# Two mixture-of-experts layers with causal linear attention between them

A Trainium2 kernel in raw Bass, and a series of changes to it. Each change is traced through the code, then its result is given.

A Python planner writes one list of steps, and each engine's block runs its own subset of that list in order, with explicit semaphores between engines and a full and a free counter for each PSUM bank. Each expert layer normalises tokens in groups of four 128-row tiles, picks the two largest of eight router logits, scatters rows by expert into DRAM, and runs 71 slots of 128 rows whose results are scattered back by token and combined. The shared expert runs as numbered units: the tensor engine fills a bank, the scalar and vector engines form TH, the scalar engine rounds it to HH, and gpsimd or the vector engine writes the remainder HL. HH and HL rotate over three buffers guarded by s_dn, and TH over two guarded by low_done. Zones of one large SBUF tensor are reused between the expert, shared-expert and attention phases.

## The inputs

The reference program's inputs, by name, type and shape:

~~~text
L0_attn_x: float32 [4, 1024, 256]
L0_attn_Wq: float32 [256, 256]
L0_attn_Wk: float32 [256, 256]
L0_attn_Wv: float32 [256, 256]
L0_attn_Wg: float32 [256, 16]
L0_attn_bg: float32 [16]
L0_attn_Wo: float32 [256, 256]
L0_attn_bo: float32 [256]
L0_ffn_gate_w: float32 [8, 256]
L0_ffn_w_gate: float32 [8, 256, 176]
L0_ffn_w_up: float32 [8, 256, 176]
L0_ffn_w_down: float32 [8, 176, 256]
L0_ffn_shgate_w: float32 [256]
L0_ffn_shw_gate: float32 [256, 352]
L0_ffn_shw_up: float32 [256, 352]
L0_ffn_shw_down: float32 [352, 256]
~~~

## The kernel

This version passes the check below. Parts that the changes do not touch are left out, as marked.

~~~python
import concourse.bass as bass
from concourse import mybir
from collections import namedtuple
from contextlib import ExitStack
import numpy as np
F32 = mybir.dt.float32
F32R = mybir.dt.float32r
U32 = mybir.dt.uint32
I32 = mybir.dt.int32
ALU = mybir.AluOpType
ACT = mybir.ActivationFunctionType
AX = mybir.AxisListType
B, L, D = 4, 1024, 256
HEADS, DH = 16, 16
E, HE, HS = 8, 176, 352
P = 128
KD = D // P
GT = 4
GN = GT * P
NT = B * L // P
NG = NT // GT
CB = L // P
NR = E + 2
VW = DH + 2
QKV = 3 * D + HEADS
LN_EPS, DEN_EPS = 1e-5, 1e-6
BETA_MIN, BETA_MAX = 0.8, 0.9995
SLOTS = 2 * NT + E - 1
ROWS = B * L
ES = ROWS + P
RW = D + 2
PADS = 2 * E - 1
HALF = GN // 2
HJ = (P, P, HS - 2 * P)
REST = HE - P
DUP = 64
ROUND = 12582912.0
C_ID = 0
C_IOTA = C_ID + P
C_HALF = C_IOTA + P
C_FIRST = C_HALF + GT
C_CAUSAL = C_FIRST
C_ONES = C_CAUSAL + P
C_BLOCK = C_ONES + P
C_ROPE = C_BLOCK + 8 * VW
C_PAR = C_ROPE + CB * 16
C_TOK = C_PAR + 2
C_OWN = C_TOK + NT + PADS
C_EXP = C_OWN + GT
C_ROW = C_EXP + 2 * P
C_ALL = C_ROW + E
def constants():
    c = np.zeros((P, C_ALL), np.float32)
    p = np.arange(P)
    c[:, C_ID:C_ID + P] = np.eye(P)
    c[:, C_IOTA:C_IOTA + P] = np.arange(P)
    c[:, C_HALF:C_HALF + GT] = -0.5
    c[:, C_CAUSAL:C_CAUSAL + P] = p[:, None] <= p[None, :]
    c[:, C_ONES:C_ONES + P] = 1.0
    c[:, C_BLOCK:C_BLOCK + 8 * VW] = (p[:, None] // DH) == (np.arange(8 * VW)[None, :] // VW)
    half = DH // 2
    inv = (np.float32(1.0) / np.float32(10000.0) ** (np.arange(half, dtype=np.float32) / np.float32(half))).astype(np.float32)
    ang = (np.arange(L, dtype=np.float32)[:, None] * inv[None, :]).astype(np.float32)
    tab = np.concatenate([np.cos(ang), np.sin(ang)], 1).astype(np.float32)
    c[:, C_ROPE:C_ROPE + CB * 16] = tab.reshape(CB, P, 16).transpose(1, 0, 2).reshape(P, CB * 16)
    c[:, C_PAR] = (p // DH) % 2 == 0
    c[:, C_PAR + 1] = (p // DH) % 2 == 1
    c[:, C_TOK:C_TOK + NT + PADS] = 2 * (np.arange(NT + PADS)[None, :] * P + p[:, None])
    c[:, C_OWN:C_OWN + GT] = (p[:, None] // 32) == np.arange(GT)[None, :]
    c[:, C_ROW:C_ROW + E] = np.arange(E) * ES - 1
    for q in range(P):
        if q % 32 < HEADS:
            h = q % 32
            c[q, C_EXP + h * DH:C_EXP + (h + 1) * DH] = 1.0
    return c
def bc(ap, axis, n):
    v = ap.unsqueeze(axis)
    s = list(v.shape)
    s[axis] = n
    return v.broadcast_to(s)
Use = namedtuple("Use", "bank n full")
Norm = namedtuple("Norm", "kind g f slot before xn used")
RINGS = {"feed": dict(T=(0, 1, 2), GU=(3, 4, 5), PY=(6, 7)),
         "experts": dict(T=(0, 1, 2, 3, 4), G=(5, 6, 7)),
         "attend": dict(T=(5, 6, 7), O=(4,), W=(0,), D=(1,))}
AHEAD = 2
LAG = 3
SLOT_OF = ((0, 1, 2, 0, 1, 2, 0, 1), (0, 2, 1, 3, 4, 0, 2, 1))
A_SLOT = (0, 2)
YGD = 4
def getr(table, key):
    return table.setdefault(key, [])
class Plan:
    def __init__(self):
        self.steps, self.at, self.norms = [], {}, []
        self.uses, self.fulls = [0] * 8, [0] * 8
        self.turn = {}
        self.phase = "feed"
        self.slot_last = {}
        self.units, self.units_by, self.low, self.low_on = 0, {}, [], "pool"
        self.pending, self.unit_key, self.rs, self.xn_turn, self.xn_last = [], [], {}, {}, {}
        self.stage()
    def take(self, key, kind="T"):
        ring = RINGS[self.phase][kind]
        k = self.turn.get((self.phase, kind), 0)
        self.turn[self.phase, kind] = k + 1
        b = ring[k % len(ring)]
        self.at[key] = Use(b, self.uses[b], self.fulls[b])
        self.uses[b] += 1
        self.fulls[b] += kind not in ("PY", "O")
    def add(self, name, *a):
        self.steps.append((name, a))
# ... lines 113 to 120 left out
    def xt(self, r, k):
        self.take(("xt", r, k))
        self.add("xt", r, k)
        self.add("xt_low", r, k)
    def rout(self, r):
        self.take(("rout", r))
        self.add("rout", r)
        self.add("top", r)
    def before(self, f, g):
        r = getr(self.rs, (f, g))
        slot = SLOT_OF[f][g]
        return [lambda: (r.append(self.norm("F", g, f, slot, ("gu", f, g, 1, 2))), self.add("stats", r[0])),
                lambda: self.add("scale", r[0], 0), lambda: self.add("scale", r[0], 1)]
    def route(self, f, g):
        r = getr(self.rs, (f, g))
        return ([lambda: self.xt(r[0], 0), lambda: self.xt(r[0], 1), lambda: self.rout(r[0]), lambda: self.add("weights", r[0]),
                 lambda: (self.take(("rank", r[0])), self.add("rank", r[0])), lambda: self.add("place", r[0])]
                + [lambda c=c: self.add("scatter", r[0], c) for c in range(GT)])
    def shared(self, f, g):
        return [lambda hf=hf, j=j: self.unit(f, g, hf, j) for hf in range(2) for j in range(3)]
# ... lines 141 to 159 left out
    def flush(self):
        if self.pending:
            self.add("hidden", self.pending[-1][4], self.pending[-1][3])
        while self.pending:
            self.down()
    def table(self, f, between):
# ... lines 166 to 168 left out
        self.take(("count", f))
        self.add("count", f)
        self.low_on = "dve"
        for s in between[:1]:
            s()
        self.add("slots", f)
        for s in between[1:]:
            s()
        self.flush()
        self.low_on = "pool"
    def experts(self, f):
        self.phase = "experts"
        self.units_by[f] = self.units
        for j in range(4):
            self.add("fetch", f, j)
        self.xg(f, 0)
        self.xg(f, 1)
        for j in range(SLOTS + 3):
            if j < SLOTS:
                self.take(("g", f, j), "G")
                self.add("expert_up", f, j)
            if 0 <= j - 1 < SLOTS:
                self.take(("ht", f, j - 1))
                self.add("expert_turn", f, j - 1)
            if 0 <= j - 2 < SLOTS:
                self.take(("y", f, j - 2))
                self.add("expert_down", f, j - 2)
            if j + 2 < SLOTS:
                self.xg(f, j + 2)
            if j + 4 < SLOTS:
                self.add("fetch", f, j + 4)
    def xg(self, f, j):
        self.take(("xg", f, j))
        self.add("expert_x", f, j)
    def stage(self):
        self.add("load", 0)
        self.add("load", 1)
        pieces = list(range(NP))
        def prepare():
            if pieces:
                k = pieces.pop(0)
                self.add("split", k)
                if k + 2 < NP:
                    self.add("load", k + 2)
        head = [self.before(0, g) for g in range(3)]
        way = [self.route(0, g) for g in range(2)]
        for s in head[0] + head[1][:1]:
            s()
        prepare()
        for s in way[0][:2] + head[1][1:] + head[2][:1]:
            s()
        prepare()
        for s in way[0][2:] + way[1][:2] + head[2][1:] + way[1][2:5]:
            s()
        for g in range(NG - 2):
            self.feed(0, g, self.shared(0, g), prepare)
        while pieces:
            prepare()
        self.table(0, self.shared(0, NG - 2))
        self.experts(0)
        self.phase = "feed"
        self.attention(self.shared(0, NG - 1))
        self.phase = "feed"
        for g in range(NG - 2):
            self.feed(1, g, self.shared(1, g) if g < 3 else [], lambda: None)
        self.table(1, self.shared(1, 3))
        self.experts(1)
        self.phase = "feed"
        rest = [s for g in range(4, NG) for s in self.shared(1, g)]
        n = len(rest)
        done = 0
        for i in range(YGD - 1):
            self.add("collect", 1, i)
        for i in range(NT):
            if i + YGD - 1 < NT:
                self.add("collect", 1, i + YGD - 1)
            self.add("combine", 1, i)
            while done * NT < (i + 1) * n and done < n:
                rest[done]()
                done += 1
            if i % GT == GT - 1 and i // GT < 4:
                self.add("store", i // GT)
        self.flush()
        for g in range(4, NG):
            self.add("store", g)
    def feed(self, f, g, units, between):
        before = self.before(f, g + 3) if g + 3 < NG else [lambda: None] * 3
        route = self.route(f, g + 2) if g + 2 < NG else [lambda: None] * 10
# ... lines 257 to 264 left out
    def attention(self, fill):
        early, late, end = {}, {}, {}
        def put(where, tick, step):
            where.setdefault(tick, []).append(step)
# ... lines 269 to 312 left out
        put(late, NT + 1, route[1][4])
        fill = list(fill)
        self.low_on = "dve"
        for n in range(-10, NT + 2):
            if n == -2:
                for s in fill:
                    s()
                fill = []
                self.flush()
                self.low_on = "pool"
                self.phase = "attend"
            if fill:
                fill.pop(0)()
            self.chunk(n, early.get(n, []), late.get(n, []), end.get(n, []))
    def beta(self, r, g):
        self.take(("beta", g))
        self.add("beta", r, g)
    def decay(self, g):
        self.take(("decay", g))
        self.add("decay", g)
    def chunk(self, n, early, late, end):
        here, new, old = 0 <= n < NT, 0 <= n + AHEAD < NT, 0 <= n - 1 < NT
        if 0 <= n - 2 < NT:
# ... lines 336 to 385 left out
NP = 2 + E // 2 + E // 2 + KD
def run(plan, parts):
    for name, a in plan.steps:
        if name in parts:
            parts[name](*a)
def build(nc, x_d, wq_d, wk_d, wv_d, wg_d, bg_d, wo_d, bo_d, gw_d, eg_d, eu_d, ed_d, sgw_d, sg_d, su_d, sd_d, c_d, rows_d, y_d, out_d):
# ... lines 392 to 394 left out
    with ctx:
        def sb(name, shape, dt=F32):
            return ctx.enter_context(nc.sbuf_tensor(name, shape, dt))
        def sem(name):
            return ctx.enter_context(nc.semaphore(name))
        X = sb("X", [P, NT, D])
        CN = sb("CN", [P, C_ALL])
        SGU = [sb(f"SGU{k}", [P, 2, KD, HS], F32R) for k in "hl"]
        SD = [sb(f"SD{k}", [P, 3, D], F32R) for k in "hl"]
        EGU = [sb(f"EGU{k}", [P, E, KD, 2 * HE], F32R) for k in "hl"]
        ED = [sb(f"ED{k}", [P, E, D], F32R) for k in "hl"]
        ER = sb("ER", [P, E, D], F32R)
        WP = [sb(f"WP{k}", [P, KD, QKV], F32R) for k in "hl"]
        WO = sb("WO", [P, KD, D])
        R32 = sb("R32", [P, KD, NR])
        WR = sb("WR", [P, KD, 2 * NR], F32R)
        BO = sb("BO", [P, D])
        HBG = sb("HBG", [HEADS, 1])
        ST = sb("ST", [P, GT, 6])
        MV = sb("MV", [P, GT, 2])
        VE = sb("VE", [P, GT])
        NM = sb("NM", [P, GT])
        RS = sb("RS", [P, GT])
        NB = sb("NB", [P, GT])
        LG = sb("LG", [P, GT, NR])
        TOP = sb("TOP", [P, GT, 8])
        IDX = sb("IDX", [P, GT, 8], U32)
        TOPI = sb("TOPI", [P, 2, GT])
        GAP = sb("GAP", [P, GT])
        GTH = sb("GTH", [P, GT])
        SGT = sb("SGT", [P, GT])
        W12 = sb("W12", [P, 2, NT])
        SGC = sb("SGC", [P, NT])
        POSU = sb("POSU", [P, 2, NT], U32)
        POS = sb("POS", [P, 2, GT])
        EJ = sb("EJ", [P, SLOTS + 1])
        YIDX = sb("YIDX", [P, 8], U32)
        EID = sb("EID", [1, SLOTS + 1], I32)
        SRC = sb("SRC", [1, SLOTS + 1], I32)
        NEI = sb("NEI", [1, E], I32)
        SLOTW, ZN = 2 * KD * GN, 10 * KD * GN
        ZH = ZN + 3 * GT * RW
        ZT = ZH + 2 * GT * D
        SIZE = ZT + 1536 + 480
        with nc.sbuf_tensor("MEMR", [P, SIZE], F32R) as MEMR:
            pass
        MEM = sb("MEM", [P, SIZE])
        def zone(a, b):
            top = [a]
            def part(n, dt=F32):
                x = top[0]
                top[0] += n
                assert top[0] <= b, (top, b)
                return MEM[:, x:x + n] if dt == F32 else MEMR[:, x:x + n]
            return part
        part = zone(0, ZN)
        XT = [[part(KD * GN, F32R).rearrange("p (k n) -> p k n", k=KD) for _ in range(2)] for _ in range(5)]
        part = zone(ZN, ZH)
        XN = [part(GT * RW).rearrange("p (c d) -> p c d", c=GT) for _ in range(3)]
        part = zone(ZH, ZT)
        HH = [part(HALF, F32R) for _ in range(3)]
        HL = [part(HALF, F32R) for _ in range(3)]
        TH = [part(HALF) for _ in range(2)]
        part = zone(3 * SLOTW, ZN)
        STG = [part(1408) for _ in range(2)]
        part = zone(ZT, ZT + 1536)
        CMPE = part((SLOTS + 1) * E).rearrange("p (j e) -> p j e", e=E)
        TILES, CUM, LEAP = (part(E) for _ in range(3))
        SRCF = part(SLOTS + 1)[0:1, :]
        FILL = part(RW + PADS - 1)
        part = zone(ZT + 1536, SIZE)
        HOT = part(2 * GT * E).rearrange("p (k t e) -> p k t e", k=2, e=E)
        TMP = part(2 * GT * E).rearrange("p (k t e) -> p k t e", k=2, e=E)
        MX, PB = (part(GT * E).rearrange("p (t e) -> p t e", e=E) for _ in range(2))
        RUN = part((NT + 1) * E).rearrange("p (t e) -> p t e", e=E)
        part = zone(ZN, SIZE)
        XG = [part(RW) for _ in range(4)]
        YS = [part(D) for _ in range(3)]
        TE = [part(HE) for _ in range(2)]
        H = [part(2 * P) for _ in range(2)]
        XGR, HTR = ([[part(D, F32R).rearrange("p (k t) -> p k t", k=2) for _ in range(2)] for _ in range(2)] for _ in range(2))
# ... lines 476 to 478 left out
        RC, RT = part(2 * D), part(2 * D)
        QK = [part(2 * D) for _ in range(2)]
        VA = [part(HEADS * VW).rearrange("p (h d) -> p h d", d=VW) for _ in range(3)]
        YG1 = [part(2 * D) for _ in range(2)]
        part = zone(ZT, ZT + 1536)
        QT, KT = ([part(2 * P).rearrange("p (a t) -> p a t", a=2) for _ in range(2)] for _ in range(2))
        BT, DP = part(P), part(P)
        EN = part(GT)
        IDEC = [part(GT * HEADS).rearrange("p (c h) -> p c h", c=GT) for _ in range(2)]
        PT = [part(2 * GT).rearrange("p (a c) -> p a c", a=2) for _ in range(3)]
        DN, RD = part(HEADS), part(HEADS)
        part = zone(ZH - GT * RW, ZH)
        QM = [part(4 * P).rearrange("p (a o t) -> p a o t", a=2, o=2) for _ in range(2)]
        part = zone(SLOTW, 2 * SLOTW)
        AM = [part(8 * P).rearrange("p (b i t) -> p b i t", b=2, i=4) for _ in range(2)]
        part = zone(ZH, ZT)
        U = [part(16 * VW).rearrange("p (a n) -> p a n", a=2) for _ in range(B)]
        DS = part(16 * VW).rearrange("p (a n) -> p a n", a=2)
        Y = part(D).rearrange("p (h d) -> p h d", d=DH)
        YT = part(D).rearrange("p (k t) -> p k t", k=KD)
        PSA = ctx.enter_context(nc.psum_tensor("PSA", [P, 8 * 512], F32))
        PS = [PSA[:, k * 512:(k + 1) * 512] for k in range(8)]
        SCORES = PSA[:, 0:4 * 512].rearrange("p (b i t) -> p b i t", b=4, i=4)
        ident = CN[:, C_ID:C_ID + P]
        causal = CN[:, C_CAUSAL:C_CAUSAL + P]
        ones = CN[:, C_ONES:C_ONES + P]
        iota = CN[:, C_IOTA:C_IOTA + P]
        tok = CN[:, C_TOK:C_TOK + NT + PADS]
        rope = CN[:, C_ROPE:C_ROPE + CB * 16].rearrange("p (t c) -> p t c", c=16)
        block2 = bc(CN[:, C_BLOCK:C_BLOCK + 8 * VW], 1, 2)
        s_full = [sem(f"bank{k}_full") for k in range(8)]
        s_free = [sem(f"bank{k}_free") for k in range(8)]
        s_const, s_tables, s_small, s_bo, s_wo = (sem(n) for n in ("const_loaded", "tables_loaded", "router_loaded", "bo_loaded", "wo_loaded"))
        s_x = [sem(f"x{g}_loaded") for g in range(NG)]
        s_stage = [sem(f"stage{k}_loaded") for k in range(2)]
        s_whi = sem("weight_high")
        s_wlo = [sem(f"stage{k}_split") for k in range(2)]
# ... lines 516 to 534 left out
        def fresh(eng, key):
            u = at[key]
            if u.n > 0:
                eng.wait_ge(s_free[u.bank], u.n)
            return PS[u.bank]
        def ready(eng, key):
            u = at[key]
            eng.wait_ge(s_full[u.bank], u.full + 1)
            return PS[u.bank]
        def taken(eng, key):
            u = at[key]
            eng.wait_ge(s_free[u.bank], u.n + 1)
        def full(key):
            return s_full[at[key].bank]
        def free(key):
            return s_free[at[key].bank]
        def shaped(ap, like):
            s = like.shape
            if len(s) == 2:
# ... lines 554 to 599 left out
        def high_by(k):
            return sum(splits[:k])
        def low_by(k):
            return sum(splits[k % 2:k + 1:2])
        DVE_PIECES = (0, 1)
        def low_engine(k, i):
            return "dve" if k in DVE_PIECES or pieces[k][1][i][3] is ER else "pool"
        def stored(r, k):
            return 128 * sum(n.kind == "F" and n.xn == k for n in norms[:r])
        first_unit = min(i for i, k in enumerate(units) if k[1] == 1)
        def f_end(f):
            return 1 + max(i for i, n in enumerate(norms) if n.kind == "F" and n.f == f)
        norm_a = {n.g: i for i, n in enumerate(norms) if n.kind == "A"}
        def routed(r):
            return sum(n.kind == "F" for n in norms[:r])
        def lows(engine, m):
            return plan.low[:m].count(engine)
        def low_done(eng, m):
            eng.wait_ge(s_hl if plan.low[m] == "pool" else s_hv, lows(plan.low[m], m) + 1)
        def y_stores(f, k):
            per = len(range(k, SLOTS, 3))
            return 16 * per * (f + 1)
        @block.sync
        def _(sp):
            sp.dma_start(X[:, 0:GT, :], x_view[:, 0]).then_inc(s_x[0], 16)
            sp.dma_start(CN[:, 0:C_FIRST], c_d[:, 0:C_FIRST]).then_inc(s_const, 16)
            def load(k):
                if k >= 2:
                    sp.wait_ge(s_wlo[k % 2], low_by(k - 2))
                stage = STG[k % 2]
                for item in pieces[k][0]:
# ... lines 631 to 634 left out
                    else:
                        rows, a, b, t, src = item
                        dst = stage[0:rows, a:b]
                        if t:
                            dst = dst.rearrange("p (t n) -> p t n", t=t)
                    sp.dma_start(dst, src).then_inc(s_stage[k % 2], 16)
                g = k + 1
                if g < NG:
                    sp.dma_start(X[:, g * GT:(g + 1) * GT, :], x_view[:, g]).then_inc(s_x[g], 16)
                if k == 1:
                    sp.dma_start(CN[:, C_FIRST:C_ALL], c_d[:, C_FIRST:C_ALL]).then_inc(s_tables, 16)
                if k == NP - 1:
                    sp.dma_start(BO[:, :], bo_d.rearrange("(a n) -> a n", a=1).broadcast_to([P, D])).then_inc(s_bo, 16)
                    sp.dma_start(WO[:, :, :], wo_d.rearrange("(k p) n -> p k n", p=P)).then_inc(s_wo, 16)
            def slots(f):
                sp.wait_ge(s_blank, f + 1)
                for w in range(E - 1):
                    sp.dma_start(rows_d[f][E * ES + w * P:E * ES + (w + 1) * P, :], FILL[:, E + w:E + w + RW]).then_inc(s_fill, 16)
                sp.wait_ge(s_ends, f + 1)
                ends = [sp.value_load(NEI[0:1, e:e + 1], min_val=e * ES, max_val=e * ES + ROWS) for e in range(E)]
                for e, end in enumerate(ends):
                    sp.dma_start(rows_d[f][bass.ds(end, P), :], FILL[:, e:e + RW]).then_inc(s_fill, 16)
            def fetch(f, j):
                if j == 0:
                    sp.wait_ge(s_slots, f + 1)
                    sp.wait_ge(s_fill, 16 * PADS * (f + 1))
                    for k in range(3):
                        sp.wait_ge(s_xst[k], stored(f_end(f), k))
                    sp.wait_ge(s_dn, plan.units_by[f])
                    for k in range(KD):
                        taken(sp, ("xt", f_end(f) - 1, k))
                if j >= 4:
                    ready(sp, ("xg", f, j - 4))
                    sp.wait_ge(s_yidx, f * SLOTS + j - 3)
                row = sp.value_load(SRC[0:1, j:j + 1], min_val=0, max_val=E * ES + (E - 2) * P)
                sp.dma_start(XG[j % 4], rows_d[f][bass.ds(row, P), :]).then_inc(s_fetch[j % 4], 16)
            def collect(f, i):
                if i == 0 and f == 1:
                    for k in range(3):
                        sp.wait_ge(s_ys[k], y_stores(1, k))
                if i == 0 and f == 0:
                    for k in range(3):
                        sp.wait_ge(s_ys[k], y_stores(0, k))
                ring = len(s_yg[f])
                if i >= ring:
                    sp.wait_ge(s_cmb, NT * f + i - ring + 1)
                sp.dma_start((YG1, YG2)[f][i % ring], y_view[f][:, i, :]).then_inc(s_yg[f][i % ring], 16)
            def store(g):
                sp.wait_ge(s_out, g + 1)
                sp.dma_start(o_view[:, g], X[:, g * GT:(g + 1) * GT, :]).then_inc(s_store, 16)
            run(plan, {"load": load, "slots": slots, "fetch": fetch, "collect": collect, "store": store})
            sp.wait_ge(s_store, 16 * NG)
        @block.gpsimd
        def _(pool):
            pool.wait_ge(s_prep, 1)
            with nc.allow_non_contiguous_dma("router columns"):
# ... lines 691 to 693 left out
                pool.dma_start(HBG[:, :], bg_d.rearrange("(p a) -> p a", a=1)).then_inc(s_small, 16)
            nc.gpsimd.memset(ER[:, :, :].bitcast(F32), 0.0).then_inc(s_clear, 1)
            pool.wait_ge(s_const, 16)
            def split(k):
                stage = STG[k % 2]
                for i, (rows, a, b, W, which) in enumerate(pieces[k][1]):
# ... lines 700 to 702 left out
                    pool.wait_ge(s_whi, high_by(k) + i + 2)
                    nc.gpsimd.tensor_tensor(lo, stage[0:rows, a:b], hi.bitcast(F32), ALU.subtract).then_inc(s_wlo[k % 2], 1)
            def stats(r):
                pool.wait_ge(s_var, r + 1)
                if r > 0:
                    pool.wait_ge(s_xn, r)
                nc.gpsimd.tensor_tensor(RS[:, :], VE[:, :], CN[:, C_HALF:C_HALF + GT], ALU.pow).then_inc(s_pow, 1)
                pool.wait_ge(s_pow, r + 1)
                nc.gpsimd.tensor_tensor(NB[:, :], NM[:, :], RS[:, :], ALU.mult).then_inc(s_rstd, 1)
            def bias(i):
                if i == 0:
                    pool.wait_ge(s_bo, 16)
                if i % GT == 0:
                    pool.wait_ge(s_xn, norm_a[i // GT] + 1)
                nc.gpsimd.tensor_tensor(X[:, i, :], X[:, i, :], BO[:, :], ALU.add).then_inc(s_boa, 1)
            def place(r):
                n = norms[r]
                pool.wait_ge(s_xn, r + 1)
                pool.wait_ge(s_pos, routed(r) + 1)
            def scatter(r, c):
                n = norms[r]
                i = n.g * GT + c
                for k in range(2):
                    pool.indirect_dma_start(out=rows_d[n.f], out_offset=bass.IndirectOffsetOnAxis(ap=POSU[:, k, i:i + 1], axis=0),
                                            in_=XN[n.xn][:, c, :], in_offset=None).then_inc(s_xst[n.xn], 16)
            def blank(f):
                nc.gpsimd.memset(FILL, 0.0).then_inc(s_zero, 1)
                pool.wait_ge(s_zero, f + 1)
                nc.gpsimd.tensor_copy(FILL[:, D + 1:D + 1 + PADS], tok[:, NT:NT + PADS]).then_inc(s_blank, 1)
            def hidden(m, j):
                h = HJ[j]
                if plan.low[m] != "pool":
                    return
                pool.wait_ge(s_hh, m + 1)
                if m >= 3:
                    pool.wait_ge(s_dn, m - 2)
                nc.gpsimd.tensor_tensor(HL[m % 3][0:h, :], TH[m % 2][0:h, :], HH[m % 3][0:h, :].bitcast(F32), ALU.subtract).then_inc(s_hl, 1)
            def expert_x(f, j):
                if j == 0:
                    pool.wait_ge(s_dn, plan.units_by[f])
                    for k in range(3):
                        pool.wait_ge(s_xst[k], stored(f_end(f), k))
                    for k in range(2):
                        h = nc.gpsimd.memset(H[k][:, :], 0.0)
                    h.then_inc(s_pads, 1)
                    pool.wait_ge(s_slots, f + 1)
                pool.wait_ge(s_fetch[j % 4], 16 * (f * len(range(j % 4, SLOTS, 4)) + j // 4 + 1))
                x = XG[j % 4]
                nc.gpsimd.tensor_scalar(YIDX[:, j % 8:j % 8 + 1], x[:, D:D + 1], EJ[:, j:j + 1], x[:, D + 1:D + 2], ALU.is_equal, ALU.add).then_inc(s_yidx, 1)
            def expert_down(f, j):
                taken(pool, ("y", f, j))
                pool.wait_ge(s_yidx, f * SLOTS + j + 1)
                pool.indirect_dma_start(out=y_d[f], out_offset=bass.IndirectOffsetOnAxis(ap=YIDX[:, j % 8:j % 8 + 1], axis=0),
                                        in_=YS[j % 3], in_offset=None).then_inc(s_ys[j % 3], 16)
            def attend_start():
                for k in range(3):
                    pool.wait_ge(s_ys[k], y_stores(0, k))
                for k in range(3):
                    nc.gpsimd.memset(VA[k][:, :, :], 1.0)
                nc.gpsimd.memset(BT[:, :], 0.0).then_inc(s_start, 1)
            def proj(n):
                taken(pool, ("qk", n))
                nc.gpsimd.tensor_tensor(RC, RC, RT, ALU.add).then_inc(s_ro, 1)
            def scale_v(n):
                va = VA[n % 3]
# ... lines 768 to 771 left out
                nc.gpsimd.tensor_tensor(va[:, :, 0:DH], va[:, :, 0:DH], bc(idec, 2, DH), ALU.mult)
                nc.gpsimd.tensor_copy(va[:, :, DH], idec).then_inc(s_va, 1)
            def state(n):
                taken(pool, ("ds", n))
                u = U[n % B]
                if n < B:
                    nc.gpsimd.tensor_tensor(u, DS, block2, ALU.mult).then_inc(s_u, 1)
                else:
                    g = n // B - 1
                    pool.wait_ge(s_av, 2 * n + 1)
                    nc.gpsimd.tensor_tensor(u, u, bc(PT[g % 3][:, :, n % B], 2, 8 * VW), ALU.mult)
                    nc.gpsimd.tensor_tensor(DS, DS, block2, ALU.mult).then_inc(s_dsm, 1)
                    pool.wait_ge(s_dsm, n - B + 1)
                    nc.gpsimd.tensor_tensor(u, u, DS, ALU.add).then_inc(s_u, 1)
            run(plan, {"split": split, "stats": stats, "bias": bias, "place": place, "scatter": scatter, "blank": blank, "hidden": hidden, "expert_x": expert_x, "expert_down": expert_down, "attend_start": attend_start,
                       "proj": proj, "scale_v": scale_v, "state": state})
        @block.scalar
        def _(act):
# ... lines 790 to 823 left out
            def gate_up(f, g, slot, hf, j, m):
                h = HJ[j]
                t = ready(act, ("gu", f, g, hf, j))
                if f == 1 and m == first_unit:
                    ready(act, ("wo", NT - 1))
                if m >= 2:
                    low_done(act, m - 2)
                a(TH[m % 2][0:h, :], t[0:h, 0:HALF], ACT.Silu).then_inc(s_th, 1)
            def hidden(m, j):
                h = HJ[j]
                taken(act, units[m])
                if m >= 3:
                    act.wait_ge(s_dn, m - 2)
                a(HH[m % 3][0:h, :], TH[m % 2][0:h, :], ACT.Copy).then_inc(s_hh, 1)
            def expert_x(f, j):
                t = ready(act, ("xg", f, j))
                if j >= 2:
                    ready(act, ("g", f, j - 2))
                a(XGR[j % 2][0][:, :, :], t[:, 0:D].rearrange("p (k t) -> p k t", k=KD), ACT.Copy).then_inc(s_xgh, 1)
            def expert_up(f, j):
                t = ready(act, ("g", f, j))
                if j >= 2:
                    taken(act, ("g", f, j - 2))
                a(TE[j % 2], t[:, 0:HE], ACT.Silu).then_inc(s_te, 1)
# ... lines 848 to 894 left out
            def state(n):
                t = ready(act, ("ds", n))
                if n > 0:
                    act.wait_ge(s_u, n)
                a(DS, t[:, 0:16 * VW].rearrange("p (a n) -> p a n", a=2), ACT.Copy).then_inc(free(("ds", n)), 1)
            def wo_turn(n):
                t = ready(act, ("wo_turn", n))
# ... lines 902 to 908 left out
        def _(dve):
# ... lines 910 to 915 left out
            def settle():
                dve.drain()
# ... lines 918 to 925 left out
            def stats(r):
# ... lines 927 to 939 left out
                v.tensor_scalar(VE[:, :], MV[:, :, 1], LN_EPS, None, ALU.add)
                v.tensor_scalar(NM[:, :], MV[:, :, 0], -1.0, None, ALU.mult).then_inc(s_var, 1)
            def tile_stats(g, c):
                settle()
# ... lines 944 to 948 left out
                dve.wait_ge(s_xh, r * KD + k + 1)
                t = PS[at["xt", r, k].bank]
                v.tensor_tensor(XT[n.slot][1][:, k, :], t[:, :], XT[n.slot][0][:, k, :].bitcast(F32), ALU.subtract).then_inc(free(("xt", r, k)), 1)
            def top(r):
                n = norms[r]
                tiles = slice(n.g * GT, (n.g + 1) * GT)
                t = ready(dve, ("rout", r))[:, 0:GT * 2 * NR].rearrange("p (c a e) -> p c a e", c=GT, a=2)
                if r == 0:
                    dve.wait_ge(s_const, 16)
                    dve.wait_ge(s_tables, 16)
                v.tensor_copy(LG[:, :, :], t[:, :, 1, :])
                settle()
                v.tensor_tensor(LG[:, :, :], t[:, :, 0, :], LG[:, :, :], ALU.add).then_inc(free(("rout", r)), 1)
                settle()
                for c in range(GT):
                    v.max(TOP[:, c, :], LG[:, c, 0:E])
                settle()
                v.tensor_tensor(GAP[:, :], TOP[:, :, 1], TOP[:, :, 0], ALU.subtract).then_inc(s_gap, 1)
                for c in range(GT):
# ... lines 968 to 979 left out
                for c in range(GT):
                    i = n.g * GT + c
                    last = v.tensor_tensor(RUN[:, i + 1, :], RUN[:, i, :], MX[:, c, :], ALU.add)
                    settle()
                last.then_inc(s_hot, 1)
            def weights(r):
                n = norms[r]
                tiles = slice(n.g * GT, (n.g + 1) * GT)
                dve.wait_ge(s_e2, n.f * NG + n.g + 1)
                v.tensor_scalar(W12[:, 0, tiles], GTH[:, :], -0.25, 0.25, ALU.mult, ALU.add)
                v.tensor_scalar(W12[:, 1, tiles], GTH[:, :], 0.25, 0.25, ALU.mult, ALU.add)
                v.tensor_scalar(SGC[:, tiles], SGT[:, :], 0.25, 0.25, ALU.mult, ALU.add)
            def gate_up(f, g, slot, hf, j, m):
                h = HJ[j]
                t = PS[at["gu", f, g, hf, j].bank]
                dve.wait_ge(s_th, m + 1)
                v.tensor_tensor(TH[m % 2][0:h, :], t[0:h, HALF:2 * HALF], TH[m % 2][0:h, :], ALU.mult).then_inc(free(("gu", f, g, hf, j)), 1)
            def hidden(m, j):
                if plan.low[m] != "dve":
                    return
                h = HJ[j]
                dve.wait_ge(s_hh, m + 1)
                if m >= 3:
                    dve.wait_ge(s_dn, m - 2)
                v.tensor_tensor(HL[m % 3][0:h, :], TH[m % 2][0:h, :], HH[m % 3][0:h, :].bitcast(F32), ALU.subtract).then_inc(s_hv, 1)
# ... lines 1005 to 1012 left out
            def place(r):
                n = norms[r]
                tiles = slice(n.g * GT, (n.g + 1) * GT)
                t = ready(dve, ("rank", r))
                v.tensor_tensor(PB, t[:, 0:GT * E].rearrange("p (t e) -> p t e", e=E), bc(CN[:, C_ROW:C_ROW + E], 1, GT), ALU.add).then_inc(free(("rank", r)), 1)
                settle()
                v.tensor_tensor(TMP, HOT, bc(PB, 1, 2), ALU.mult)
                settle()
                v.tensor_reduce(POS[:, :, :], TMP, AX.X, ALU.add)
                settle()
                v.tensor_copy(POSU[:, :, tiles], POS[:, :, :]).then_inc(s_pos, 1)
            def slots(f):
                t = ready(dve, ("count", f))
                v.scalar_tensor_tensor(NEI[:, :], t[0:1, 0:E], 1.0, CN[0:1, C_ROW:C_ROW + E], ALU.add, ALU.add).then_inc(s_ends, 1)
                v.tensor_scalar(TILES, t[:, 0:E], 63.5, 1.0 / P, ALU.add, ALU.mult).then_inc(free(("count", f)), 1)
                settle()
                v.tensor_scalar(TILES, TILES, ROUND, -ROUND, ALU.add, ALU.add)
                settle()
                v.tensor_tensor_scan(CUM, TILES, TILES, 0.0, ALU.add, ALU.max)
                v.tensor_scalar(LEAP, TILES, -float(P), float(ES), ALU.mult, ALU.add)
                settle()
                v.tensor_tensor(CMPE, bc(iota[:, 0:SLOTS + 1], 2, E), bc(CUM, 1, SLOTS + 1), ALU.is_ge)
                settle()
                v.tensor_reduce(EJ[:, :], CMPE, AX.X, ALU.add)
                settle()
                v.tensor_scalar(EJ[:, :], EJ[:, :], float(E - 1), None, ALU.min)
                v.tensor_tensor(CMPE[0:1], CMPE[0:1], bc(LEAP[0:1], 1, SLOTS + 1), ALU.mult)
                settle()
                v.tensor_copy(EID[:, :], EJ[0:1, :]).then_inc(s_eid, 1)
                v.tensor_reduce(SRCF, CMPE[0:1], AX.X, ALU.add)
                settle()
                v.scalar_tensor_tensor(SRC[:, :], iota[0:1, 0:SLOTS + 1], float(P), SRCF, ALU.mult, ALU.add).then_inc(s_slots, 1)
            def expert_x(f, j):
                dve.wait_ge(s_xgh, f * SLOTS + j + 1)
                t = PS[at["xg", f, j].bank]
                v.tensor_tensor(XGR[j % 2][1][:, :, :], t[:, 0:D].rearrange("p (k t) -> p k t", k=KD), XGR[j % 2][0][:, :, :].bitcast(F32),
                                ALU.subtract).then_inc(free(("xg", f, j)), 1)
            def expert_up(f, j):
                t = PS[at["g", f, j].bank]
                dve.wait_ge(s_te, f * SLOTS + j + 1)
                if j == 0:
                    dve.wait_ge(s_pads, f + 1)
# ... lines 1055 to 1058 left out
                v.tensor_tensor(h[:, P:2 * P].rearrange("p (a n) -> p a n", a=2)[:, :, 0:REST], bc(t[:, HE + P:2 * HE], 1, 2),
                                bc(TE[j % 2][:, P:HE], 1, 2), ALU.mult).then_inc(free(("g", f, j)), 1)
            def expert_turn(f, j):
                dve.wait_ge(s_hth, f * SLOTS + j + 1)
                t = PS[at["ht", f, j].bank]
                v.tensor_tensor(HTR[j % 2][1][:, :, :], t[:, 0:D].rearrange("p (k t) -> p k t", k=2), HTR[j % 2][0][:, :, :].bitcast(F32),
# ... lines 1065 to 1073 left out
            def store(g):
                settle()
                v.sem_inc(s_out, 1)
            def beta_decay(g):
# ... lines 1078 to 1083 left out
                settle()
                v.tensor_scalar(EN, CN[:, C_OWN:C_OWN + GT], DP[:, P - 1:P], None, ALU.mult).then_inc(s_dp, 1)
            def decay(g):
                t = ready(dve, ("decay", g))
# ... lines 1088 to 1094 left out
            def proj(n):
                t = ready(dve, ("qk", n))[:, :].rearrange("p (h a d) -> p h a d", a=2, d=8)
                if n == 0:
                    dve.wait_ge(s_tables, 16)
                tb = rope[:, n // B, :]
                rc = RC.rearrange("p (h a d) -> p h a d", a=2, d=8)
# ... lines 1101 to 1105 left out
                v.scalar_tensor_tensor(rt[:, :, 0, :], t[:, :, 1, :], -1.0, sin, ALU.mult, ALU.mult)
                v.tensor_tensor(rt[:, :, 1, :], t[:, :, 0, :], sin, ALU.mult).then_inc(free(("qk", n)), 1)
            def phi(n):
                dve.wait_ge(s_ex, n + 1)
# ... lines 1110 to 1112 left out
            def mask(n, h):
                dve.wait_ge(s_sc, 4 * n + 4)
                if n >= 1:
                    dve.wait_ge(s_av, 2 * n + h - 1)
                v.tensor_tensor(AM[h], SCORES[:, 2 * h:2 * h + 2], bc(bc(causal, 1, 4), 1, 2), ALU.mult).then_inc(s_mask, 1)
            def attend(n):
                g, c = n // GT, n % GT
# ... lines 1120 to 1124 left out
                settle()
                v.tensor_tensor(Y, o[:, :, 0:DH], bc(RD, 2, DH), ALU.mult).then_inc(free(("o", n)), 1)
            def wo_add(n):
                t = ready(dve, ("wo", n))
                dve.wait_ge(s_boa, n + 1)
                v.tensor_tensor(X[:, n, :], t[:, 0:D], X[:, n, :], ALU.add).then_inc(free(("wo", n)), 1)
# ... lines 1131 to 1135 left out
        def _(pe):
            mm = nc.tensor.matmul
            PASSES = ((0, 0), (0, 1), (1, 0))
            def split_done(k):
                pe.wait_ge(s_wlo[k % 2], low_by(k))
# ... lines 1141 to 1162 left out
            def gate_up(f, g, slot, hf, j, m):
                h = HJ[j]
                key = ("gu", f, g, hf, j)
                t = fresh(pe, key)
                if f == 0 and g == 0 and hf == 0 and j == 0:
                    split_done(0)
                for w in range(2):
                    i = 0
                    for k in range(KD):
                        for a, b in PASSES:
                            last = mm(t[0:h, w * HALF:(w + 1) * HALF], SGU[b][:, w, k, j * P:j * P + h],
                                      XT[slot][a][:, k, hf * HALF:(hf + 1) * HALF], start=i == 0, stop=i == 3 * KD - 1, skip_group_check=True)
                            i += 1
                last.then_inc(full(key), 1)
# ... lines 1177 to 1198 left out
            def count(f):
                t = fresh(pe, ("count", f))
                mm(t[:, 0:E], ones, RUN[:, NT, :], start=True, stop=True).then_inc(full(("count", f)), 1)
            def expert_x(f, j):
                t = fresh(pe, ("xg", f, j))
                pe.wait_ge(s_fetch[j % 4], 16 * (f * len(range(j % 4, SLOTS, 4)) + j // 4 + 1))
                for k in range(KD):
                    last = nc.tensor.transpose(t[:, k * P:(k + 1) * P], XG[j % 4][:, k * P:(k + 1) * P], ident)
                last.then_inc(full(("xg", f, j)), 1)
# ... lines 1208 to 1229 left out
            def expert_down(f, j):
# ... lines 1231 to 1237 left out
                mm(o, ht[0][0:DUP + REST, 1, :], ER[0:DUP + REST, bass.ds(e, 1), :], start=False, stop=False)
                mm(o, ht[1][0:DUP + REST, 1, :], ER[0:DUP + REST, bass.ds(e, 1), :], start=False, stop=True).then_inc(full(("y", f, j)), 1)
            def beta(r, g):
                t = fresh(pe, ("beta", g))
# ... lines 1242 to 1289 left out
            def state(n):
                t = fresh(pe, ("ds", n))
                for a in range(2):
                    last = mm(t[:, a * 8 * VW:(a + 1) * 8 * VW], QK[n % 2][:, D + a * P:D + (a + 1) * P], VA[n % 3][:, 8 * a:8 * a + 8, :],
                              start=True, stop=True, skip_group_check=True)
                last.then_inc(full(("ds", n)), 1)
            def values(n, h):
                if h == 0:
# ... lines 1298 to 1332 left out
_INS = ["L0_attn_x", "L0_attn_Wq", "L0_attn_Wk", "L0_attn_Wv", "L0_attn_Wg", "L0_attn_bg", "L0_attn_Wo", "L0_attn_bo",
        "L0_ffn_gate_w", "L0_ffn_w_gate", "L0_ffn_w_up", "L0_ffn_w_down", "L0_ffn_shgate_w", "L0_ffn_shw_gate",
        "L0_ffn_shw_up", "L0_ffn_shw_down"]
def kernel(**inputs):
    import concourse.bacc as _bacc
    from concourse.bass_utils import run_bass_kernel_spmd as _run
    nc = _bacc.Bacc("TRN2", target_bir_lowering=False, num_devices=1)
    arrays, args = {}, []
    for name in _INS:
        a = np.ascontiguousarray(inputs[name])
        arrays[f"in_{name}"] = a
        args.append(nc.dram_tensor(f"in_{name}", a.shape, mybir.dt.from_np(a.dtype), kind="ExternalInput").ap())
    c = constants()
    arrays["in_constants"] = c
    args.append(nc.dram_tensor("in_constants", c.shape, F32, kind="ExternalInput").ap())
    args.append([nc.dram_tensor(f"expert_rows{f}", (E * ES + (E - 1) * P, RW), F32).ap() for f in range(2)])
    args.append([nc.dram_tensor(f"expert_out{f}", (2 * ROWS + 2 * P * PADS, D), F32).ap() for f in range(2)])
    args.append(nc.dram_tensor("out", (B, L, D), F32, kind="ExternalOutput").ap())
    build(nc, *args)
    r = _run(nc, [arrays], core_ids=[0])
    return r.results[0]["out"]
~~~

## The check

Each version is built for the chip and then run in the instruction-level simulator with its race detector on. The run must end, and the outputs must be finite and agree with the reference within bounds. A version can fail by a data race (a PSUM bank conflict among them), a semaphore race, a deadlock, NaN or inf, wrong values, a read of memory that it has not written, or a refusal by the build. The simulator fills memory that was never written with NaN and refuses most reads of bytes that still belong to an earlier tile.

## Change 1, to the kernel above

This one passes the check and is taken as given; a later change starts from it.

~~~diff
--- before.py
+++ after.py
@@ -175,7 +175,7 @@
         for s in between[1:]:
             s()
         self.flush()
-        self.low_on = "pool"
+        self.low_on = "dve"
     def experts(self, f):
         self.phase = "experts"
         self.units_by[f] = self.units
@@ -319,7 +319,7 @@
                     s()
                 fill = []
                 self.flush()
-                self.low_on = "pool"
+                self.low_on = "dve"
                 self.phase = "attend"
             if fill:
                 fill.pop(0)()
~~~

## Change 2, on top of change 1

~~~diff
--- before.py
+++ after.py
@@ -97,7 +97,7 @@
         self.turn = {}
         self.phase = "feed"
         self.slot_last = {}
-        self.units, self.units_by, self.low, self.low_on = 0, {}, [], "pool"
+        self.units, self.units_by, self.low, self.low_on = 0, {}, [], "dve"
         self.pending, self.unit_key, self.rs, self.xn_turn, self.xn_last = [], [], {}, {}, {}
         self.stage()
     def take(self, key, kind="T"):
@@ -986,8 +986,8 @@
                 n = norms[r]
                 tiles = slice(n.g * GT, (n.g + 1) * GT)
                 dve.wait_ge(s_e2, n.f * NG + n.g + 1)
-                v.tensor_scalar(W12[:, 0, tiles], GTH[:, :], -0.25, 0.25, ALU.mult, ALU.add)
-                v.tensor_scalar(W12[:, 1, tiles], GTH[:, :], 0.25, 0.25, ALU.mult, ALU.add)
+                v.tensor_scalar(W12[:, 0, tiles], GTH[:, :], 0.25, 0.25, ALU.mult, ALU.add)
+                v.tensor_scalar(W12[:, 1, tiles], GTH[:, :], -0.25, 0.25, ALU.mult, ALU.add)
                 v.tensor_scalar(SGC[:, tiles], SGT[:, :], 0.25, 0.25, ALU.mult, ALU.add)
             def gate_up(f, g, slot, hf, j, m):
                 h = HJ[j]
~~~

The change starts low_on at "dve", so hidden on the vector engine computes HL for every unit, and it exchanges the signs of GTH in the two planes of W12. Two things are to be checked: whether every wait for an HL write is met through s_hv when s_hl is never raised, and whether W12[:, 0] and W12[:, 1] hold the weights of the first and second expert that combine expects.

In the version it starts from, `table` and `attention` assign only "dve" to `low_on`; with the new initial value every entry of `plan.low` is "dve". `low_done(eng, m)` then picks `s_hv` with the count `lows("dve", m) + 1` = m + 1. The vector engine's `hidden` raises `s_hv` once for each unit in order, and gpsimd's `hidden` returns at once. The scalar engine's `gate_up` calls `low_done(act, m - 2)`, which asks for m - 1 increments, the last from unit m - 2. Every wait is met and none names `s_hl`.

`GAP` is the second logit minus the first, so it is never positive. With GTH as the tanh of half that gap, `0.25 - 0.25*GTH` is half the two-way softmax weight of the larger logit, and it stood in plane 0. The row index, `x[:, D + 1:D + 2]` plus the comparison with EJ, is unchanged, as is `collect`. Each output row of an expert is therefore multiplied by its partner's weight. For rows a and b the sum moves by 0.5*GTH*(a - b), zero only where the logits tie or the rows agree. Both layers suffer this, and the output is wrong.

Verdict: it gives wrong values.

Result: the version gave wrong values.

~~~text
output 0 (4, 1024, 256): relative error 7.978e-01 (under 2e-2 is asked for); farthest at (3, 955, 59): -15.078836441040039 for 3.491961717605591
~~~

## Change 3, to the kernel above

~~~diff
--- before.py
+++ after.py
@@ -97,7 +97,7 @@
         self.turn = {}
         self.phase = "feed"
         self.slot_last = {}
-        self.units, self.units_by, self.low, self.low_on = 0, {}, [], "pool"
+        self.units, self.units_by, self.low, self.low_on = 0, {}, [], "dve"
         self.pending, self.unit_key, self.rs, self.xn_turn, self.xn_last = [], [], {}, {}, {}
         self.stage()
     def take(self, key, kind="T"):
@@ -175,7 +175,7 @@
         for s in between[1:]:
             s()
         self.flush()
-        self.low_on = "pool"
+        self.low_on = "dve"
     def experts(self, f):
         self.phase = "experts"
         self.units_by[f] = self.units
~~~

The change sets low_on to "dve" at the start and after table, leaving gpsimd the HL subtraction only for units planned between attention's flush and the second table. Two things are to be checked: whether low_done's counts on s_hl and s_hv match the increments across each switch of engine, and whether every HL buffer is rewritten only after s_dn shows that its previous reader has finished.

`shared` yields six units for a group. Layer 0's eight groups give units 0 to 47, now all "dve". After attention's flush, `feed` runs groups 0 to 2 of layer 1, units 48 to 65, on "pool". `table(1)` takes 66 to 71 on "dve", and 72 to 95 stay there. `lows` counts only earlier units of the same engine: unit 48 asks for `s_hl` 1 and unit 65 for 18, while unit 66 asks for `s_hv` 49 and unit 95 for 78. Each `hidden` raises its own semaphore once per unit in that order, so counts and increments agree at both switches.

HL[m % 3] last held unit m - 3. Both copies of `hidden` wait for `s_dn` >= m - 2, the downs of units 0 to m - 3. At unit 48 gpsimd replaces unit 45's HL after 46 downs; at unit 66 the vector engine replaces unit 63's after 64. The first write after layer 1's experts, unit 72, also waits for `s_hh`. That follows the PE's `gate_up`, issued after the last `expert_down`, and the Trainium skill's TensorE page says matmuls complete in program order.

Verdict: it passes the check.

Result: the version passed the check.

## Change 4, to the kernel above

~~~diff
--- before.py
+++ after.py
@@ -175,7 +175,7 @@
         for s in between[1:]:
             s()
         self.flush()
-        self.low_on = "pool"
+        self.low_on = "dve"
     def experts(self, f):
         self.phase = "experts"
         self.units_by[f] = self.units
~~~

The change leaves low_on at "dve" after table, so the shared-expert units run beside the final combine steps have HL computed by the vector engine. Two things are to be checked: whether those HL writes come after the last reads of the HTR buffers in the same memory, and whether hidden's waits on s_hh and s_dn can be met from its place among combine and gate_up in the vector queue.

Counted from ZN, XG, YS, TE, H and XGR take 3688 columns, so HTR lies at 3688 to 4712; HL starts at 3096 + 768 and lies at 3864 to 4632. They overlap. HTR's last reader is the PE's `expert_down` for slot 70 of layer 1. The first HL write after it, unit 72, waits for `s_hh`, which the scalar engine raises after `taken(act, units[m])`. That needs the vector engine's `gate_up`, behind `s_th`, behind the full count of the PE's `gate_up`. The plan puts that step after `experts(1)`, and the Trainium skill's TensorE page says matmuls start and complete in program order. The HTR reads are therefore over.

`s_hh` >= m + 1 needs two things: the bank freed by `gate_up` of unit m, earlier in the vector queue, and `s_dn` >= m - 2, on which the scalar engine's `hidden` waits too: the downs of units 0 to m - 3, whose HL comes from earlier `hidden` steps. The vector engine's own `s_dn` wait has that same threshold, so it is already met when `s_hh` arrives. `collect`, which feeds `combine`, waits on `s_ys` and `s_cmb`; neither counts shared-expert units. No circle closes.

Verdict: it passes the check.

Result: the version passed the check.

## Change 5, to the kernel above

~~~diff
--- before.py
+++ after.py
@@ -97,7 +97,7 @@
         self.turn = {}
         self.phase = "feed"
         self.slot_last = {}
-        self.units, self.units_by, self.low, self.low_on = 0, {}, [], "pool"
+        self.units, self.units_by, self.low, self.low_on = 0, {}, [], "dve"
         self.pending, self.unit_key, self.rs, self.xn_turn, self.xn_last = [], [], {}, {}, {}
         self.stage()
     def take(self, key, kind="T"):
~~~

The change starts low_on at "dve", so HL for the first layer's shared-expert units before table is computed by the vector engine instead of gpsimd. Two things are to be checked: whether the vector engine's waits in hidden on s_hh and s_dn depend only on steps that can finish before it, and whether low_done's counts on s_hv and s_hl stay right when gpsimd takes its first unit in layer 1.

The vector engine's `hidden(m)` waits for `s_hh` >= m + 1. The scalar engine raises it after `taken(act, units[m])`, which the vector engine's `gate_up` of unit m supplies from earlier in its own queue, and after `s_dn` >= m - 2. Those are the downs of units 0 to m - 3, whose HL subtractions, for m in layer 0, also stand earlier in the vector queue. The vector engine's own `s_dn` wait repeats the same threshold, so it is met once `s_hh` arrives. The chain through the bank's free count also shows that the `gate_up` write of TH has completed before `hidden` reads it. None of these waits needs a later vector step.

`shared` gives six units per group, so layer 0 holds units 0 to 47, all "dve" now that the initial value agrees with `table` and the attention fill. After the flush `low_on` is "pool", and unit 48 is gpsimd's first: `low_done` asks `s_hl` for `lows("pool", 48) + 1` = 1, exactly its first increment. `table(1)` returns to "dve" at unit 66, where 48 earlier vector units make the count 49 on `s_hv`. Both `hidden` copies and `low_done` read the same `plan.low[m]`, so semaphore and count agree.

Verdict: it passes the check.

Result: the version passed the check.
